# A change to a kernel

A Trainium2 kernel in raw Bass. Each change is traced through the code before it is run; then its result is given, and at the end why.

## The inputs

The reference program's inputs, by name, type and shape:

~~~text
x: float32 [32, 56, 128]
ctx_768: float32 [32, 1500, 96]
g_xattn: float32 [1]
g_ffn: float32 [1]
L0_xattn_Wq: float32 [128, 128]
L0_xattn_bq: float32 [128]
L0_xattn_Wk: float32 [96, 128]
L0_xattn_bk: float32 [128]
L0_xattn_Wv: float32 [96, 128]
L0_xattn_bv: float32 [128]
L0_xattn_Wo: float32 [128, 128]
L0_xattn_bo: float32 [128]
L0_ffn_Wg: float32 [128, 8]
L0_ffn_bg: float32 [8]
L0_ffn_W1: float32 [8, 128, 512]
L0_ffn_b1: float32 [8, 512]
L0_ffn_W2: float32 [8, 512, 128]
L0_ffn_b2: float32 [8, 128]
~~~

## The kernel

This version passes the check below. Parts that the changes do not touch are left out, as marked.

~~~python
from contextlib import ExitStack
import concourse.bass as bass
from concourse import mybir
F32 = mybir.dt.float32
F32R = mybir.dt.float32r
ALU = mybir.AluOpType
ACT = mybir.ActivationFunctionType
AX_X = mybir.AxisListType.X
P = 128
def gated_xattn_moe(nc, x, ctx, g_xattn, g_ffn, Wq, bq, Wk, bk, Wv, bv, Wo, bo,
                    Wg, bg, W1, b1, W2, b2, out):
    B, NQ, D = x.shape
    _, NK, KD = ctx.shape
    HEADS = 16
    HD = D // HEADS
    SCALE = float(HD) ** -0.5
    LN_EPS, GATE_EPS = 1e-5, 1e-12
    KT = 12
    KP = NK // KT
    HQ = HEADS * NQ
    HALF = HQ // 2
    SIDE = P // 2
    CR = KD + 1
    GT = 4
    NG = KT // GT
    CK = GT * KP
    MT = HQ // P
    MN = MT * NG
    PAIRS = HEADS // 2
    PQ = 2 * NQ
    VW = 32
    J, R = 4, 2
    TOK = B * NQ
    TT = TOK // P
    NE, HID = W1.shape[0], W1.shape[2]
    SL = HID // P
    NU = NE * SL
    CH = TOK // HALF
    TOP = 2
    GATE_STEPS = 19
    EARLY_LOADS, LATE_LOADS = 13, 6
    assert KT * KP == NK and MT * P == HQ and TT * P == TOK and CH * HALF == TOK and D == P
    with ExitStack() as stack:
        def sb(name, shape, dt=F32):
            return stack.enter_context(nc.sbuf_tensor(name, shape, dt))
        def psum(name, shape):
            return stack.enter_context(nc.psum_tensor(name, shape, F32))
        def sem(name):
            return stack.enter_context(nc.semaphore(name))
        x1_dram = nc.dram_tensor("x1_scratch", [TOK, D], F32, kind="Internal").ap()
# ... lines 51 to 88 left out
        key_h = sb("key_h", [P, KT, KP], F32R)
        keys = sb("keys", [P, 2, 2, 2, KT, KP], F32R)
        key_hl = [[keys[:, k, 0, n] for n in range(2)] for k in range(2)]
        key_h1 = [[keys[:, k, 1, n] for n in range(2)] for k in range(2)]
# ... lines 93 to 100 left out
        x_res = [sb(f"x_res{k}", [NQ, D]) for k in range(2)]
        x_bo = [sb(f"x_bo{k}", [NQ, D]) for k in range(2)]
        x1 = [sb(f"x1_{k}", [NQ, D]) for k in range(2)]
        xn = sb("xn", [NQ, D])
# ... lines 105 to 109 left out
        xn2 = sb("xn2", [NQ, D])
# ... lines 111 to 154 left out
        ln_done = [sem(f"ln{n}_done") for n in (1, 2)]
        xn_transposed = sem("xn_transposed")
        xnT_copied = sem("xnT_copied")
        q_projected = sem("q_projected")
        q_copied = sem("q_copied")
# ... lines 160 to 167 left out
        k_h_ready = sem("k_h_ready")
        k_l_ready = sem("k_l_ready")
        k_copied = sem("k_copied")
# ... lines 171 to 181 left out
        acc_copied = sem("acc_copied")
# ... lines 183 to 192 left out
        x2_l_ready = sem("x2_l_ready")
# ... lines 194 to 212 left out
        def row(v):
            return v.rearrange("(a n) -> a n", a=1)
        def column(v):
            return v.rearrange("(p a) -> p a", a=1)
        def batches(engine, main):
            main(0, 0, True, False)
            with engine.Fori(0, (B - 2) // 2) as i:
                main(2 * i + 1, 1, False, False)
                main(2 * i + 2, 0, False, False)
            main(B - 1, 1, False, True)
        def uses(b, k):
            return 16 * (b // 2) + 16 if isinstance(b, int) else 8 * (b - k) + 16
        block = stack.enter_context(nc.Block())
        @block.sync
        def _(sp):
            for b in range(2):
                sp.dma_start(x_res[b][:], x[b]).then_inc(x_res_loaded[b], 16)
                sp.dma_start(nat[b][:, :, 0:KD], ctx_v[b]).then_inc(nat_loaded[b], 16)
            def load_ctx(b, k):
                sp.wait_ge(ctx_transposed, NG * b - NG)
                sp.dma_start(nat[k][:, :, 0:KD], ctx_v[b]).then_inc(nat_loaded[k], 16)
            def copy_keys(b, k):
                sp.wait_ge(k_h_ready, NG * b + NG)
                sp.dma_start(key_h1[k][0][0:SIDE].bitcast(F32), key_h[0:SIDE].bitcast(F32)).then_inc(k_copied, 16)
                sp.dma_start(key_h1[k][1][SIDE:P].bitcast(F32), key_h[SIDE:P].bitcast(F32)).then_inc(k_copied, 16)
            def store(b, k):
                sp.wait_ge(x1_ready, b + 1)
                sp.dma_start(x1_b[b], x1[k][:]).then_inc(x1_stored[k], 16)
            def load_x(b, k):
                sp.wait_ge(x_bo_ready, b - 1)
                sp.wait_ge(ln_done[0], b - 1)
                sp.dma_start(x_res[k][:], x[b]).then_inc(x_res_loaded[k], 16)
            load_ctx(2, 0)
            copy_keys(0, 0)
            load_x(2, 0)
            sp.dma_start(w1[:], W1.rearrange("e d h -> d e h")).then_inc(w_loaded, 16)
            sp.dma_start(w2[:], W2.rearrange("e (s p) d -> p (e s) d", p=P)).then_inc(w_loaded, 16)
            load_ctx(3, 1)
            copy_keys(1, 1)
            load_x(3, 1)
            with sp.Fori(0, (B - 4) // 2) as i:
                for k in range(2):
                    load_ctx(2 * i + 4 + k, k)
                    copy_keys(2 * i + 2 + k, k)
                    store(2 * i + k, k)
                    load_x(2 * i + 4 + k, k)
            for b in (B - 2, B - 1):
                copy_keys(b, b % 2)
                store(b - 2, b % 2)
            for b in (B - 2, B - 1):
                store(b, b % 2)
            for k in range(2):
                sp.wait_ge(x1_stored[k], 16 * (B // 2))
            sp.dma_start(tok[:], x1_tok).then_inc(x1_loaded, 16)
            for n in range(4):
                sp.wait_ge(y_ready, n + 1)
                tiles = slice(4 * n, min(4 * n + 4, TT))
                sp.dma_start(out_tok[:, tiles], tok[:, tiles]).then_inc(out_stored, 16)
            sp.wait_ge(out_stored, 64)
        @block.gpsimd
        def _(pool):
# ... lines 274 to 301 left out
            def root(n, count):
                pool.wait_ge(ln_var[n], count)
                nc.gpsimd.tensor_tensor(out=var_eps[n][:], in0=mean_var[n][:, 1:2], in1=ln_eps_c[:], op=ALU.add
                                        ).then_inc(ln_eps[n], 1)
                pool.wait_ge(ln_eps[n], count)
                nc.gpsimd.tensor_tensor(out=rstd[n][:], in0=var_eps[n][:], in1=minus_half[:], op=ALU.pow
                                        ).then_inc(ln_rstd[n], 1)
            def diagonals(b, k):
                pool.wait_ge(q_copied, b + 1)
                nc.gpsimd.tensor_tensor(
                    out=q_h[k][:],
                    in0=q_full[:].rearrange("p (a q) -> p a q", a=1).to_broadcast([P, HEADS, NQ]),
                    in1=head_mask[:].rearrange("p (h a) -> p h a", a=1).to_broadcast([P, HEADS, NQ]),
                    op=ALU.mult).then_inc(q_h_ready, 1)
                pool.wait_ge(q_split, b + 1)
                for n in range(2):
                    last = nc.gpsimd.tensor_tensor(
                        out=q_lh[k][:, n],
                        in0=q_pair[:, n:n + 1, :].to_broadcast([P, HEADS // 2, NQ]),
                        in1=side_mask[:].rearrange("p (h a) -> p h a", a=1).to_broadcast([P, HEADS // 2, NQ]),
                        op=ALU.mult)
                last.then_inc(q_lh_ready, 1)
            def residual_bias(b, k, first):
                pool.wait_ge(x_res_loaded[k], uses(b, k))
                if not first:
                    pool.wait_ge(x1_ready, b - 1)
                    pool.wait_ge(x1_stored[k], uses(b, k) - 16)
                nc.gpsimd.tensor_tensor(out=x_bo[k][:], in0=x_res[k][:], in1=bo_gated[:],
                                        op=ALU.add).then_inc(x_bo_ready, 1)
# ... lines 331 to 333 left out
            for n, rows in ((0, slice(SIDE, P)), (1, slice(0, SIDE))):
                for k in range(2):
                    nc.gpsimd.memset(key_h1[k][n][rows].bitcast(F32), 1.0).then_inc(ones_ready, 1)
                pool.wait_ge(ones_ready, 4 + 2 * n)
            for k in range(2):
                nc.gpsimd.memset(val[k][:, :, :, HD * 2:VW], 1.0).then_inc(ones_ready, 1)
            pool.wait_ge(ones_ready, 8)
            pool.wait_ge(bo_ready, 1)
            residual_bias(0, 0, True)
            def main(b, k, first, last):
                if not last:
                    root(0, b + 2)
                    diagonals(b + 1, 1 - k)
                if not first:
                    root(1, b)
                if not last:
                    residual_bias(b + 1, 1 - k, first)
            batches(pool, main)
            root(1, B)
            pool.wait_ge(scored, KT * B)
            pool.wait_ge(w_loaded, 32)
            for e in range(NE):
# ... lines 356 to 360 left out
        def _(act):
            H0, H1 = slice(0, SIDE), slice(SIDE, P)
            for dst, src in ((wk_rows[0:KD, :], Wk), (wk_rows[KD:CR, :], row(bk)),
# ... lines 364 to 368 left out
                             (bo_b[:], row(bo).to_broadcast([NQ, D]))):
                act.dma_start(dst, src).then_inc(early_loaded, 16)
            for dst, src in ((wo[:], Wo), (wg[:], Wg), (bg_b[:], row(bg).to_broadcast([P, NE])),
                             (b1_rows[:], b1.rearrange("e (s p) -> (e s) p", p=P)),
                             (b2_r[0:NE, :], b2), (b2_r[NE:2 * NE, :], b2)):
                act.dma_start(dst, src).then_inc(late_loaded, 16)
            def ctx_high(b, g):
                act.wait_ge(ctx_transposed, NG * b + g + 1)
                nc.scalar.activation(ctx_h[:, GT * g:GT * g + GT, :],
                                     prep_ps[0:CR, g % 2, 0:CK].rearrange("c (t p) -> c t p", p=KP),
                                     ACT.Copy).then_inc(ctx_h_ready, 1)
            def key_high(b, k, g, first):
                act.wait_ge(k_projected, NG * b + g + 1)
                if g == 0 and not first:
                    act.wait_ge(k_copied, 32 * b)
                src = prep_ps[:, 1 - g % 2, 0:CK].rearrange("c (t p) -> c t p", p=KP)
                tiles = slice(GT * g, GT * g + GT)
                nc.scalar.activation(key_h[:, tiles], src, ACT.Copy)
                nc.scalar.activation(key_hl[k][0][H0, tiles], src[H0], ACT.Copy)
                nc.scalar.activation(key_hl[k][1][H1, tiles], src[H1], ACT.Copy).then_inc(k_h_ready, 1)
            def copy_xnT(b):
                act.wait_ge(xn_transposed, b + 1)
                nc.scalar.activation(xnT[:], misc_ps[:, 0:NQ], ACT.Copy).then_inc(xnT_copied, 1)
            def copy_q(b):
                act.wait_ge(q_projected, b + 1)
                if not (isinstance(b, int) and b == 0):
                    act.wait_ge(q_lh_ready, b)
                nc.scalar.activation(q_pair[:], misc_ps[:, P + NQ:P + 2 * NQ].rearrange("p (a q) -> p a q", a=1)
                                     .to_broadcast([P, 2, NQ]), ACT.Identity, bias=bq_c[:, 1:2])
                nc.scalar.activation(q_full[:], misc_ps[:, P:P + NQ], ACT.Identity, bias=bq_c[:, 0:1]
                                     ).then_inc(q_copied, 1)
            def copy_row(b, k):
                act.wait_ge(max_row_done, b + 1)
                nc.scalar.activation(q_h[k][SIDE:SIDE + 1, 0:HEADS // 2, :],
                                     prep_ps[0:1, 0, 0:HALF].rearrange("a (h q) -> a h q", q=NQ),
                                     ACT.Copy).then_inc(max_row_half0, 1)
            def values(b, k, g):
                act.wait_ge(val_done, NG * b + g + 1)
                nc.scalar.activation(val[k][:, GT * g:GT * g + GT, :, 0:2 * HD],
                                     misc_ps[0:KP, :].rearrange("k (t p d) -> k t p d", t=GT, d=2 * HD),
                                     ACT.Copy).then_inc(val_copied, 1)
            def finish_acc(b):
                act.wait_ge(pv_done, KT * b + KT)
                nc.scalar.activation(acc[:].rearrange("p r a q -> p (r a q)"), pv_ps[:, 0:R * PQ],
                                     ACT.Copy).then_inc(acc_copied, 1)
            def finish_heads(b):
                act.wait_ge(heads_transposed, b + 1)
                nc.scalar.activation(headsT[:], misc_ps[:, 0:NQ], ACT.Copy).then_inc(headsT_copied, 1)
            def tokens_high(b):
                act.wait_ge(x2_transposed, b + 1)
                nc.scalar.activation(x2_h[:, bass.ds(b * NQ, NQ)], misc_ps[:, 0:NQ], ACT.Copy
                                     ).then_inc(x2_h_ready, 1)
# ... lines 421 to 424 left out
            copy_q(0)
            ctx_high(0, 2)
            for g in range(NG):
                key_high(0, 0, g, True)
            nc.scalar.activation(gate_tanh[:], gate_in[:], ACT.Tanh).then_inc(tanh_ready, 1)
            for g in range(NG):
                values(0, 0, g)
            act.wait_ge(b1_transposed, 1)
            nc.scalar.activation(b1_c[:], misc_ps[:, 0:NU], ACT.Copy).then_inc(xnT_copied, 1)
            copy_row(0, 0)
            def main(b, k, first, last):
                c, m = b + 1, 1 - k
                for t in range(KT):
                    act.wait_ge(scored, KT * b + t + 1)
                    if not (first and t < 2):
                        act.wait_ge(pv_done, KT * b + t - 1)
                    nc.scalar.activation(prob[t % 2][:].rearrange("p (n q) -> p n q", n=2),
                                         scores_ps[0:KP, t % 2, :, 0:HALF], ACT.Exp,
                                         scale=SCALE).then_inc(exp_done, 1)
                    if t == 0 and not first:
                        finish_acc(b - 1)
                    if not last:
                        if t == 0:
                            ctx_high(c, 0)
                            ctx_high(c, 1)
                        if t == 1:
                            ctx_high(c, 2)
                            copy_xnT(c)
                        if t == 2:
                            key_high(c, m, 0, False)
                            copy_q(c)
                            key_high(c, m, 1, False)
                        if t == 3:
                            key_high(c, m, 2, False)
                    if t == 4 and not first:
                        finish_heads(b - 1)
                    if not last and 6 <= t <= 8:
                        values(c, m, t - 6)
                    if t == 10 and not first:
                        tokens_high(b - 1)
                if not last:
                    copy_row(c, m)
            batches(act, main)
            finish_acc(B - 1)
            finish_heads(B - 1)
# ... lines 470 to 472 left out
            with act.Fori(0, CH) as n:
# ... lines 474 to 480 left out
                nc.scalar.activation(sumT[:, bass.ds(n * HALF, HALF)], pv_ps[:, 0:HALF],
                                     ACT.Copy).then_inc(sum_copied, 1)
        @block.vector
        def _(dve):
            H0, H1 = slice(0, SIDE), slice(SIDE, P)
            def norm_stats(n, src, b):
                nc.vector.bn_stats(stats[n][:], src).then_inc(ln_stats[n], 1)
                dve.wait_ge(ln_stats[n], b + 1)
            def norm_var(n):
                nc.vector.bn_aggr(mean_var[n][:], stats[n][:]).then_inc(ln_var[n], 1)
            def norm_apply(n, dst, src, b):
                dve.wait_ge(ln_rstd[n], b + 1)
                nc.vector.tensor_scalar(dst, src, mean_var[n][:, 0:1], rstd[n][:], ALU.subtract, ALU.mult
                                        ).then_inc(ln_done[n], 1)
            def ctx_low(b, g):
                dve.wait_ge(ctx_h_ready, NG * b + g + 1)
                nc.vector.tensor_tensor(ctx_l[:, GT * g:GT * g + GT, :],
                                        prep_ps[0:CR, g % 2, 0:CK].rearrange("c (t p) -> c t p", p=KP),
                                        ctx_h[:, GT * g:GT * g + GT, :].bitcast(F32),
                                        ALU.subtract).then_inc(ctx_l_ready, 1)
            def key_low(b, k, g):
                dve.wait_ge(k_h_ready, NG * b + g + 1)
                src = prep_ps[:, 1 - g % 2, 0:CK].rearrange("c (t p) -> c t p", p=KP)
                tiles = slice(GT * g, GT * g + GT)
                nc.vector.tensor_tensor(key_hl[k][0][H1, tiles], src[H0], key_h[H0, tiles].bitcast(F32), ALU.subtract)
                nc.vector.tensor_tensor(key_hl[k][1][H0, tiles], src[H1], key_h[H1, tiles].bitcast(F32), ALU.subtract
                                        ).then_inc(k_l_ready, 1)
            def split_q(b):
                dve.wait_ge(q_copied, b + 1)
                nc.vector.tensor_copy(q_round[:], q_full[:]).then_inc(q_rounded, 1)
                dve.wait_ge(q_rounded, b + 1)
                nc.vector.tensor_tensor(q_pair[H0, 0, :], q_full[H0], q_round[H0].bitcast(F32), ALU.subtract)
                nc.vector.tensor_tensor(q_pair[H1, 1, :], q_full[H1], q_round[H1].bitcast(F32), ALU.subtract
                                        ).then_inc(q_split, 1)
            def reduce_chunk(b, n):
                dve.wait_ge(max_scored, MN * b + n + 1)
                nc.vector.reduce_max(part_max[:, n // NG, n % NG:n % NG + 1], prep_ps[:, n % 2, 0:CK],
                                     AX_X).then_inc(max_reduced, 1)
            def negate_max(b):
                dve.wait_ge(max_reduced, MN * (b + 1))
                nc.vector.tensor_reduce(neg_max[:], part_max[:], AX_X, ALU.max, negate=True).then_inc(neg_max_ready, 1)
            def copy_row(b, k):
                dve.wait_ge(max_row_done, b + 1)
                nc.vector.tensor_copy(q_h[k][0:1, HEADS // 2:, :],
                                      prep_ps[0:1, 1, 0:HALF].rearrange("a (h q) -> a h q", q=NQ)
                                      ).then_inc(max_row_half1, 1)
            def normalise(b):
                v = misc_ps[0:NQ, :].rearrange("q (r a j w) -> q r a j w", r=R, a=2, j=J)
                dve.wait_ge(acc_transposed, b + 1)
                nc.vector.reciprocal(den_inv[:].rearrange("q (n a) -> q n a", a=1),
                                     misc_ps[0:NQ, :].rearrange("q (n w) -> q n w", w=VW)[:, :, 2 * HD:2 * HD + 1]
                                     ).then_inc(den_ready, 1)
                dve.wait_ge(den_ready, b + 1)
                for a in range(2):
                    for r in range(R):
                        o = heads[:].rearrange("q (r j a d) -> q r a j d", r=R, j=J, a=2)[:, r, a]
                        d = den_inv[:].rearrange("q (r a j w) -> q r a j w", r=R, a=2, w=1)[:, r, a]
                        ins = nc.vector.tensor_tensor(o, v[:, r, a, :, HD * a:HD * a + HD],
                                                      d.to_broadcast([NQ, J, HD]), ALU.mult)
                ins.then_inc(heads_ready, 1)
            def residual(b, k):
                dve.wait_ge(projected, b + 1)
                dve.wait_ge(x_bo_ready, b + 1)
                nc.vector.scalar_tensor_tensor(out=x1[k][:], in0=misc_ps[0:NQ, 0:D], scalar=gate_tanh[0:NQ, 0:1],
                                               in1=x_bo[k][:], op0=ALU.mult, op1=ALU.add).then_inc(x1_ready, 1)
                dve.wait_ge(x1_ready, b + 1)
                norm_stats(1, x1[k][:], b)
            def tokens_low(b):
                dve.wait_ge(x2_h_ready, b + 1)
                cols = bass.ds(b * NQ, NQ)
                nc.vector.tensor_tensor(x2_l[:, cols], misc_ps[:, 0:NQ], x2_h[:, cols].bitcast(F32), ALU.subtract
                                        ).then_inc(x2_l_ready, 1)
            def load_stats(b, k):
                dve.wait_ge(x_res_loaded[k], uses(b, k))
                norm_stats(0, x_res[k][:], b)
# ... lines 556 to 570 left out
            for n in range(MN):
                reduce_chunk(0, n)
            negate_max(0)
            dve.wait_ge(tanh_ready, 1)
            nc.vector.tensor_scalar(bo_gated[:], bo_b[:], gate_tanh[0:NQ, 0:1], None, ALU.mult).then_inc(bo_ready, 1)
            copy_row(0, 0)
            dve.wait_ge(late_loaded, LATE_LOADS * 16)
            nc.vector.tensor_copy(expert_pick[:], sumT[0:2 * NE, 0:NE * P].rearrange("g (e p) -> g e p", e=NE)
                                  ).then_inc(weights_split, 1)
            nc.vector.tensor_copy(wg_h[:], wg[:]).then_inc(weights_split, 1)
            nc.vector.tensor_copy(b2_h[:], b2_r[:]).then_inc(weights_split, 1)
            dve.wait_ge(weights_split, 7)
            nc.vector.tensor_tensor(wg_l[:], wg[:], wg_h[:].bitcast(F32), ALU.subtract).then_inc(weights_split, 1)
            nc.vector.tensor_tensor(b2_l[:], b2_r[:], b2_h[:].bitcast(F32), ALU.subtract).then_inc(weights_split, 1)
            def main(b, k, first, last):
                c, m = b + 1, 1 - k
                for t in range(KT):
                    if not last:
                        if t == 0:
                            load_stats(c, m)
                            ctx_low(c, 0)
                            norm_var(0)
                            ctx_low(c, 1)
                            norm_apply(0, xn[:], x_res[m][:], c)
                        if t == 1:
                            ctx_low(c, 2)
                        if t == 2:
                            key_low(c, m, 0)
                            split_q(c)
                            key_low(c, m, 1)
                        if t == 3:
                            key_low(c, m, 2)
                    if not first:
                        if t == 3:
                            normalise(b - 1)
                        if t == 5:
                            residual(b - 1, 1 - k)
                            if last:
                                norm_var(1)
                        if t == 8:
                            norm_apply(1, xn2[:], x1[1 - k][:], b - 1)
                    if not last and 4 <= t <= 10:
                        for n in range(NG):
                            reduce_chunk(c, NG * (t - 4) + n)
                            if t == 5 and n == 0 and not first:
                                norm_var(1)
                    if not first and t == 10:
                        tokens_low(b - 1)
                if not last:
                    negate_max(c)
                    copy_row(c, m)
            batches(dve, main)
            normalise(B - 1)
            residual(B - 1, 1)
# ... lines 625 to 628 left out
            def step(ins):
                steps[0] += 1
                ins.then_inc(gate_step, 1)
                dve.wait_ge(gate_step, steps[0])
            def over_experts(v):
                return v.rearrange("p (t a) -> p t a", a=1).to_broadcast([P, TT, NE])
# ... lines 635 to 687 left out
        def _(pe):
            mm = nc.tensor.matmul
            def ctx_transpose(b, k, g, first):
                if g == 0:
                    pe.wait_ge(nat_loaded[k], uses(b, k))
                    if not first:
                        pe.wait_ge(max_row_half0, b)
                if g == 1 and not first:
                    pe.wait_ge(max_row_half1, b)
                if g == 2:
                    pe.wait_ge(ctx_l_ready, NG * b + 1)
                for t in range(GT):
                    last = nc.tensor.transpose(prep_ps[0:CR, g % 2, t * KP:(t + 1) * KP],
                                               nat[k][:, GT * g + t, :], ident[0:KP, 0:KP])
                last.then_inc(ctx_transposed, 1)
            def transpose_xn(b):
                nc.tensor.transpose(misc_ps[:, 0:NQ], xn[:], ident[0:NQ, 0:NQ]).then_inc(xn_transposed, 1)
            def project_q(b):
                pe.wait_ge(xnT_copied, b + 1 + (0 if isinstance(b, int) and b == 0 else 1))
                for n in range(2):
                    last = mm(misc_ps[:, P + n * NQ:P + (n + 1) * NQ], wq[:, n, :], xnT[:], start=True, stop=True)
                last.then_inc(q_projected, 1)
            def project_keys(b, g):
                if g == 0:
                    pe.wait_ge(ctx_l_ready, NG * b + 2)
                elif g == 1:
                    pe.wait_ge(ctx_l_ready, NG * b + 3)
                else:
                    pe.wait_ge(k_l_ready, NG * b + 1)
                o = prep_ps[:, 1 - g % 2, 0:CK]
                high, low = (v[:, GT * g:GT * g + GT, :] for v in (ctx_h, ctx_l))
                mm(o, wk_h[:], high, start=True, stop=False)
                mm(o, wk_l[:], high, start=False, stop=False)
                mm(o, wk_h[:], low, start=False, stop=True).then_inc(k_projected, 1)
            def make_values(b, g, first):
                if g == 0:
                    if not first:
                        pe.wait_ge(x1_ready, b - 1)
                else:
                    pe.wait_ge(val_copied, NG * b + g)
                for t in range(GT):
                    o = misc_ps[0:KP, t * D:(t + 1) * D]
                    mm(o, ctx_h[:, GT * g + t, :], wv_h[:], start=True, stop=False)
                    mm(o, ctx_h[:, GT * g + t, :], wv_l[:], start=False, stop=False)
                    last = mm(o, ctx_l[:, GT * g + t, :], wv_h[:], start=False, stop=True)
                last.then_inc(val_done, 1)
            def max_chunk(b, k, n):
                if n == 0:
                    pe.wait_ge(q_h_ready, b + 1)
                    pe.wait_ge(k_l_ready, NG * b + 2)
                elif n == 1:
                    pe.wait_ge(k_l_ready, NG * b + 3)
                else:
                    pe.wait_ge(max_reduced, MN * b + n - 1)
                g = n % NG
                mm(prep_ps[:, n % 2, 0:CK], q_h[k][:].rearrange("p h q -> p (h q)")[:, n // NG * P:(n // NG + 1) * P],
                   key_h[:, GT * g:GT * g + GT, :], start=True, stop=True).then_inc(max_scored, 1)
            def max_row(b):
                pe.wait_ge(neg_max_ready, b + 1)
                for j in range(MT):
                    for lo, hi in (((0, P),) if j != MT // 2 else ((0, SIDE), (SIDE, P))):
                        half, col = divmod(j * P + lo, HALF)
                        last = nc.tensor.transpose(prep_ps[0:1, half, col:col + hi - lo],
                                                   neg_max[lo:hi, j:j + 1], ident[lo:hi, lo:hi])
                last.then_inc(max_row_done, 1)
            def score_half(b, k, t, n, first):
                if t == 0 and n == 0:
                    pe.wait_ge(k_copied, 32 * b + 32)
                    pe.wait_ge(q_lh_ready, b + 1)
                    pe.wait_ge(max_row_half0, b + 1)
                if t == 0 and n == 1:
                    pe.wait_ge(max_row_half1, b + 1)
                if n == 0 and not (first and t < 2):
                    pe.wait_ge(exp_done, KT * b + t - 1)
                o = scores_ps[0:KP, t % 2, n, 0:HALF]
                mm(o, key_hl[k][n][:, t, :], q_lh[k][:, n].rearrange("p h q -> p (h q)"), start=True, stop=False)
                last = mm(o, key_h1[k][n][:, t, :],
                          q_h[k][:].rearrange("p h q -> p (h q)")[:, n * HALF:(n + 1) * HALF],
                          start=False, stop=True)
                if n == 1:
                    last.then_inc(scored, 1)
            def value_tile(b, k, t, first):
                pe.wait_ge(exp_done, KT * b + t + 1)
                if t == 0:
                    pe.wait_ge(val_copied, NG * b + NG)
                    if not first:
                        pe.wait_ge(acc_copied, b)
                for r in range(R):
                    for j in range(J):
                        p = J * r + j
                        last = mm(pv_ps[VW * j:VW * j + VW, r * PQ:(r + 1) * PQ], val[k][:, t, p, :],
                                  prob[t % 2][:, p * PQ:(p + 1) * PQ], start=(t == 0 and r == 0), stop=(t == KT - 1),
                                  skip_group_check=True)
                last.then_inc(pv_done, 1)
            def transpose_acc(b):
                for r in range(R):
                    for a in range(2):
                        n = 2 * r + a
                        last = nc.tensor.transpose(misc_ps[0:NQ, n * P:(n + 1) * P], acc[:, r, a, :], ident[:])
                last.then_inc(acc_transposed, 1)
            def transpose_heads(b):
                nc.tensor.transpose(misc_ps[:, 0:NQ], heads[:], ident[0:NQ, 0:NQ]).then_inc(heads_transposed, 1)
            def project(b):
                pe.wait_ge(headsT_copied, b + 1)
                mm(misc_ps[0:NQ, 0:D], headsT[:], wo[:], start=True, stop=True).then_inc(projected, 1)
            def transpose_x2(b):
                nc.tensor.transpose(misc_ps[:, 0:NQ], xn2[:], ident[0:NQ, 0:NQ]).then_inc(x2_transposed, 1)
# ... lines 795 to 804 left out
            for g in range(NG):
                project_keys(0, g)
            pe.wait_ge(q_copied, 1)
            for n in range(MN):
                if n < NG:
# ... lines 810 to 813 left out
            nc.tensor.transpose(misc_ps[:, 0:NU], b1_rows[:], ident[0:NU, 0:NU]).then_inc(b1_transposed, 1)
            max_row(0)
            pe.wait_ge(ones_ready, 8)
            def main(b, k, first, last):
                c, m = b + 1, 1 - k
                for t in range(KT):
                    maxima = not last and 4 <= t <= 10
                    if t == 0 and not first:
                        value_tile(b - 1, m, KT - 1, False)
                    score_half(b, k, t, 0, first)
                    if maxima:
                        max_chunk(c, m, NG * (t - 4))
                    score_half(b, k, t, 1, first)
                    if maxima:
                        max_chunk(c, m, NG * (t - 4) + 1)
                    if t == 1 and not last:
                        pe.wait_ge(ln_done[0], c + 1)
                        pe.wait_ge(xnT_copied, b + 2)
                    if not last:
                        if t == 0:
                            ctx_transpose(c, m, 0, False)
                            ctx_transpose(c, m, 1, False)
                        if t == 1:
                            ctx_transpose(c, m, 2, False)
                            transpose_xn(c)
                        if t == 2:
                            project_q(c)
                            project_keys(c, 0)
                            project_keys(c, 1)
                        if t == 3:
                            project_keys(c, 2)
                    if not first and t in (3, 4, 10):
                        if t == 3:
                            pe.wait_ge(acc_copied, b)
                            if not last:
                                pe.wait_ge(q_copied, c + 1)
                        if t == 4:
                            pe.wait_ge(heads_ready, b)
                        if t == 10:
                            pe.wait_ge(ln_done[1], b)
                            if not last:
                                pe.wait_ge(val_copied, NG * c + NG)
                    if t >= 1:
                        value_tile(b, k, t - 1, first)
                    if not first:
                        if t == 3:
                            transpose_acc(b - 1)
                        if t == 4:
                            transpose_heads(b - 1)
                        if t == 5:
                            project(b - 1)
                        if t == 10:
                            transpose_x2(b - 1)
                    if not last and 6 <= t <= 8:
                        make_values(c, t - 6, first)
                    if maxima:
                        max_chunk(c, m, NG * (t - 4) + 2)
                    if t == KT - 1 and not last:
                        max_row(c)
            batches(pe, main)
            value_tile(B - 1, 1, KT - 1, False)
            pe.wait_ge(acc_copied, B)
            pe.wait_ge(x2_l_ready, B - 1)
            transpose_acc(B - 1)
            pe.wait_ge(heads_ready, B)
            transpose_heads(B - 1)
            project(B - 1)
            pe.wait_ge(ln_done[1], B)
            transpose_x2(B - 1)
            pe.wait_ge(x2_l_ready, B)
            pe.wait_ge(weights_split, 9)
            for t in range(TT):
# ... lines 886 to 904 left out
                def hidden(u):
                    e, s = u // SL, u % SL
                    o = scores_ps[:, (u % 4) // 2, u % 2, 0:HALF]
                    wh = w1_h[:, e, s * P:(s + 1) * P]
                    mm(o, wh, x2_h[:, tokens], start=True, stop=False)
                    mm(o, wh, x2_l[:, tokens], start=False, stop=False)
                    mm(o, w1_l[:, e, s * P:(s + 1) * P], x2_h[:, tokens], start=False, stop=True
                       ).then_inc(hidden_done, 1)
                def accumulate(u):
                    mm(pv_ps[:, 0:HALF], w2[:, u, :], gated[:, u % 3, :], start=False, stop=(u == NU - 1)
                       ).then_inc(summed, 1)
# ... lines 916 to 943 left out
_INS = ['x', 'ctx_768', 'g_xattn', 'g_ffn', 'L0_xattn_Wq', 'L0_xattn_bq', 'L0_xattn_Wk', 'L0_xattn_bk',
        'L0_xattn_Wv', 'L0_xattn_bv', 'L0_xattn_Wo', 'L0_xattn_bo', 'L0_ffn_Wg', 'L0_ffn_bg', 'L0_ffn_W1',
        'L0_ffn_b1', 'L0_ffn_W2', 'L0_ffn_b2']
_OUT = ((32, 56, 128), 'float32')
def kernel(**inputs):
# ... lines 949 to 954 left out
    for name in _INS:
        a = _np.ascontiguousarray(inputs[name])
        arrays[f"in_{name}_dram"] = a
        args.append(nc.dram_tensor(f"in_{name}_dram", a.shape, _mybir.dt.from_np(a.dtype), kind="ExternalInput").ap())
    shape, dtype = _OUT
    out = nc.dram_tensor("out_0_dram", shape, _mybir.dt.from_np(_np.dtype(dtype)), kind="ExternalOutput").ap()
# ... lines 961 to 964 left out
~~~

## The check

Each version is built for the chip and then run in the instruction-level simulator with its race detector on. The run must end, and the outputs must be finite and agree with the reference within bounds. A version can fail by a data race, a semaphore race, a deadlock, NaN or inf, wrong values, a read of memory that it has not written, or a refusal by the build. The simulator fills memory that was never written with NaN and refuses most reads of bytes that still belong to an earlier tile.

## Change 1, to the kernel above

~~~diff
--- before.py
+++ after.py
@@ -215,11 +215,14 @@
         def column(v):
             return v.rearrange("(p a) -> p a", a=1)
         def batches(engine, main):
-            main(0, 0, True, False)
-            with engine.Fori(0, (B - 2) // 2) as i:
-                main(2 * i + 1, 1, False, False)
-                main(2 * i + 2, 0, False, False)
-            main(B - 1, 1, False, True)
+            main(0, 0, 2)
+            with engine.Fori(0, (B - 4) // 2) as i:
+                main(2 * i + 1, 1, 2)
+                main(2 * i + 2, 0, 2)
+            for b in range(B - 3, B):
+                main(b, b % 2, min(2, B - 1 - b))
+        def is_first(b):
+            return isinstance(b, int) and b == 0
         def uses(b, k):
             return 16 * (b // 2) + 16 if isinstance(b, int) else 8 * (b - k) + 16
         block = stack.enter_context(nc.Block())
@@ -233,8 +236,10 @@
                 sp.dma_start(nat[k][:, :, 0:KD], ctx_v[b]).then_inc(nat_loaded[k], 16)
             def copy_keys(b, k):
                 sp.wait_ge(k_h_ready, NG * b + NG)
-                sp.dma_start(key_h1[k][0][0:SIDE].bitcast(F32), key_h[0:SIDE].bitcast(F32)).then_inc(k_copied, 16)
-                sp.dma_start(key_h1[k][1][SIDE:P].bitcast(F32), key_h[SIDE:P].bitcast(F32)).then_inc(k_copied, 16)
+                for n, rows in ((0, slice(0, SIDE)), (1, slice(SIDE, P))):
+                    sp.dma_start(keys[rows, k, :, n].bitcast(F32),
+                                 key_h[rows].bitcast(F32).rearrange("p (a t) n -> p a t n", a=1)
+                                 .to_broadcast([SIDE, 2, KT, KP])).then_inc(k_copied, 16)
             def store(b, k):
                 sp.wait_ge(x1_ready, b + 1)
                 sp.dma_start(x1_b[b], x1[k][:]).then_inc(x1_stored[k], 16)
@@ -242,25 +247,28 @@
                 sp.wait_ge(x_bo_ready, b - 1)
                 sp.wait_ge(ln_done[0], b - 1)
                 sp.dma_start(x_res[k][:], x[b]).then_inc(x_res_loaded[k], 16)
+            def main(b, k, ahead, more):
+                c, m = b + 1, 1 - k
+                if more:
+                    load_ctx(b + 3, m)
+                if ahead >= 1:
+                    copy_keys(c, m)
+                if not is_first(b):
+                    store(b - 1, m)
+                if more:
+                    load_x(b + 3, m)
             load_ctx(2, 0)
             copy_keys(0, 0)
             load_x(2, 0)
+            main(0, 0, 2, True)
             sp.dma_start(w1[:], W1.rearrange("e d h -> d e h")).then_inc(w_loaded, 16)
             sp.dma_start(w2[:], W2.rearrange("e (s p) d -> p (e s) d", p=P)).then_inc(w_loaded, 16)
-            load_ctx(3, 1)
-            copy_keys(1, 1)
-            load_x(3, 1)
             with sp.Fori(0, (B - 4) // 2) as i:
-                for k in range(2):
-                    load_ctx(2 * i + 4 + k, k)
-                    copy_keys(2 * i + 2 + k, k)
-                    store(2 * i + k, k)
-                    load_x(2 * i + 4 + k, k)
-            for b in (B - 2, B - 1):
-                copy_keys(b, b % 2)
-                store(b - 2, b % 2)
-            for b in (B - 2, B - 1):
-                store(b, b % 2)
+                main(2 * i + 1, 1, 2, True)
+                main(2 * i + 2, 0, 2, True)
+            for b in range(B - 3, B):
+                main(b, b % 2, min(2, B - 1 - b), False)
+            store(B - 1, 1)
             for k in range(2):
                 sp.wait_ge(x1_stored[k], 16 * (B // 2))
             sp.dma_start(tok[:], x1_tok).then_inc(x1_loaded, 16)
@@ -338,16 +346,18 @@
             for k in range(2):
                 nc.gpsimd.memset(val[k][:, :, :, HD * 2:VW], 1.0).then_inc(ones_ready, 1)
             pool.wait_ge(ones_ready, 8)
+            root(0, 2)
             pool.wait_ge(bo_ready, 1)
             residual_bias(0, 0, True)
-            def main(b, k, first, last):
-                if not last:
-                    root(0, b + 2)
+            def main(b, k, ahead):
+                if ahead >= 1:
                     diagonals(b + 1, 1 - k)
-                if not first:
+                if not is_first(b):
                     root(1, b)
-                if not last:
-                    residual_bias(b + 1, 1 - k, first)
+                if ahead >= 1:
+                    residual_bias(b + 1, 1 - k, is_first(b))
+                if ahead >= 2:
+                    root(0, b + 3)
             batches(pool, main)
             root(1, B)
             pool.wait_ge(scored, KT * B)
@@ -377,21 +387,19 @@
                 nc.scalar.activation(ctx_h[:, GT * g:GT * g + GT, :],
                                      prep_ps[0:CR, g % 2, 0:CK].rearrange("c (t p) -> c t p", p=KP),
                                      ACT.Copy).then_inc(ctx_h_ready, 1)
-            def key_high(b, k, g, first):
+            def key_high(b, g, first):
                 act.wait_ge(k_projected, NG * b + g + 1)
                 if g == 0 and not first:
                     act.wait_ge(k_copied, 32 * b)
                 src = prep_ps[:, 1 - g % 2, 0:CK].rearrange("c (t p) -> c t p", p=KP)
                 tiles = slice(GT * g, GT * g + GT)
-                nc.scalar.activation(key_h[:, tiles], src, ACT.Copy)
-                nc.scalar.activation(key_hl[k][0][H0, tiles], src[H0], ACT.Copy)
-                nc.scalar.activation(key_hl[k][1][H1, tiles], src[H1], ACT.Copy).then_inc(k_h_ready, 1)
+                nc.scalar.activation(key_h[:, tiles], src, ACT.Copy).then_inc(k_h_ready, 1)
             def copy_xnT(b):
                 act.wait_ge(xn_transposed, b + 1)
                 nc.scalar.activation(xnT[:], misc_ps[:, 0:NQ], ACT.Copy).then_inc(xnT_copied, 1)
             def copy_q(b):
                 act.wait_ge(q_projected, b + 1)
-                if not (isinstance(b, int) and b == 0):
+                if not is_first(b):
                     act.wait_ge(q_lh_ready, b)
                 nc.scalar.activation(q_pair[:], misc_ps[:, P + NQ:P + 2 * NQ].rearrange("p (a q) -> p a q", a=1)
                                      .to_broadcast([P, 2, NQ]), ACT.Identity, bias=bq_c[:, 1:2])
@@ -425,15 +433,18 @@
             copy_q(0)
             ctx_high(0, 2)
             for g in range(NG):
-                key_high(0, 0, g, True)
+                key_high(0, g, True)
             nc.scalar.activation(gate_tanh[:], gate_in[:], ACT.Tanh).then_inc(tanh_ready, 1)
             for g in range(NG):
                 values(0, 0, g)
             act.wait_ge(b1_transposed, 1)
             nc.scalar.activation(b1_c[:], misc_ps[:, 0:NU], ACT.Copy).then_inc(xnT_copied, 1)
             copy_row(0, 0)
-            def main(b, k, first, last):
-                c, m = b + 1, 1 - k
+            for g in range(NG):
+                ctx_high(1, g)
+            copy_xnT(1)
+            def main(b, k, ahead):
+                c, m, first = b + 1, 1 - k, is_first(b)
                 for t in range(KT):
                     act.wait_ge(scored, KT * b + t + 1)
                     if not (first and t < 2):
@@ -443,27 +454,28 @@
                                          scale=SCALE).then_inc(exp_done, 1)
                     if t == 0 and not first:
                         finish_acc(b - 1)
-                    if not last:
+                    if ahead >= 1:
                         if t == 0:
-                            ctx_high(c, 0)
-                            ctx_high(c, 1)
+                            key_high(c, 0, False)
+                            copy_q(c)
+                            key_high(c, 1, False)
                         if t == 1:
-                            ctx_high(c, 2)
-                            copy_xnT(c)
-                        if t == 2:
-                            key_high(c, m, 0, False)
-                            copy_q(c)
-                            key_high(c, m, 1, False)
-                        if t == 3:
-                            key_high(c, m, 2, False)
-                    if t == 4 and not first:
+                            key_high(c, 2, False)
+                    if t == 3 and not first:
                         finish_heads(b - 1)
-                    if not last and 6 <= t <= 8:
-                        values(c, m, t - 6)
-                    if t == 10 and not first:
+                    if ahead >= 1 and 5 <= t <= 7:
+                        values(c, m, t - 5)
+                    if t == 8 and not first:
                         tokens_high(b - 1)
-                if not last:
-                    copy_row(c, m)
+                    if ahead >= 1 and t == 9:
+                        copy_row(c, m)
+                    if ahead >= 2:
+                        if t == 10:
+                            ctx_high(b + 2, 0)
+                            ctx_high(b + 2, 1)
+                        if t == 11:
+                            ctx_high(b + 2, 2)
+                            copy_xnT(b + 2)
             batches(act, main)
             finish_acc(B - 1)
             finish_heads(B - 1)
@@ -571,9 +583,14 @@
             for n in range(MN):
                 reduce_chunk(0, n)
             negate_max(0)
+            load_stats(1, 1)
+            norm_var(0)
+            norm_apply(0, xn[:], x_res[1][:], 1)
             dve.wait_ge(tanh_ready, 1)
             nc.vector.tensor_scalar(bo_gated[:], bo_b[:], gate_tanh[0:NQ, 0:1], None, ALU.mult).then_inc(bo_ready, 1)
             copy_row(0, 0)
+            for g in range(NG):
+                ctx_low(1, g)
             dve.wait_ge(late_loaded, LATE_LOADS * 16)
             nc.vector.tensor_copy(expert_pick[:], sumT[0:2 * NE, 0:NE * P].rearrange("g (e p) -> g e p", e=NE)
                                   ).then_inc(weights_split, 1)
@@ -582,43 +599,46 @@
             dve.wait_ge(weights_split, 7)
             nc.vector.tensor_tensor(wg_l[:], wg[:], wg_h[:].bitcast(F32), ALU.subtract).then_inc(weights_split, 1)
             nc.vector.tensor_tensor(b2_l[:], b2_r[:], b2_h[:].bitcast(F32), ALU.subtract).then_inc(weights_split, 1)
-            def main(b, k, first, last):
-                c, m = b + 1, 1 - k
+            def main(b, k, ahead):
+                c, m, first = b + 1, 1 - k, is_first(b)
                 for t in range(KT):
-                    if not last:
+                    if ahead >= 1:
                         if t == 0:
-                            load_stats(c, m)
-                            ctx_low(c, 0)
-                            norm_var(0)
-                            ctx_low(c, 1)
-                            norm_apply(0, xn[:], x_res[m][:], c)
-                        if t == 1:
-                            ctx_low(c, 2)
-                        if t == 2:
                             key_low(c, m, 0)
                             split_q(c)
                             key_low(c, m, 1)
-                        if t == 3:
+                        if t == 1:
                             key_low(c, m, 2)
                     if not first:
                         if t == 3:
                             normalise(b - 1)
                         if t == 5:
-                            residual(b - 1, 1 - k)
-                            if last:
+                            residual(b - 1, m)
+                            if ahead == 0:
                                 norm_var(1)
-                        if t == 8:
-                            norm_apply(1, xn2[:], x1[1 - k][:], b - 1)
-                    if not last and 4 <= t <= 10:
+                        if t == 7:
+                            norm_apply(1, xn2[:], x1[m][:], b - 1)
+                    if ahead >= 1 and 2 <= t <= 8:
                         for n in range(NG):
-                            reduce_chunk(c, NG * (t - 4) + n)
+                            reduce_chunk(c, NG * (t - 2) + n)
                             if t == 5 and n == 0 and not first:
                                 norm_var(1)
-                    if not first and t == 10:
+                    if ahead >= 1 and t == 8:
+                        negate_max(c)
+                    if not first and t == 9:
                         tokens_low(b - 1)
-                if not last:
-                    negate_max(c)
-                    copy_row(c, m)
+                    if ahead >= 2 and t == 9:
+                        load_stats(b + 2, k)
+                    if ahead >= 1 and t == 9:
+                        copy_row(c, m)
+                    if ahead >= 2:
+                        if t == 10:
+                            norm_var(0)
+                            ctx_low(b + 2, 0)
+                            norm_apply(0, xn[:], x_res[k][:], b + 2)
+                            ctx_low(b + 2, 1)
+                        if t == 11:
+                            ctx_low(b + 2, 2)
             batches(dve, main)
             normalise(B - 1)
             residual(B - 1, 1)
@@ -703,7 +723,7 @@
             def transpose_xn(b):
                 nc.tensor.transpose(misc_ps[:, 0:NQ], xn[:], ident[0:NQ, 0:NQ]).then_inc(xn_transposed, 1)
             def project_q(b):
-                pe.wait_ge(xnT_copied, b + 1 + (0 if isinstance(b, int) and b == 0 else 1))
+                pe.wait_ge(xnT_copied, 1 if is_first(b) else b + 2)
                 for n in range(2):
                     last = mm(misc_ps[:, P + n * NQ:P + (n + 1) * NQ], wq[:, n, :], xnT[:], start=True, stop=True)
                 last.then_inc(q_projected, 1)
@@ -814,62 +834,69 @@
             nc.tensor.transpose(misc_ps[:, 0:NU], b1_rows[:], ident[0:NU, 0:NU]).then_inc(b1_transposed, 1)
             max_row(0)
             pe.wait_ge(ones_ready, 8)
-            def main(b, k, first, last):
-                c, m = b + 1, 1 - k
+            for g in range(NG):
+                ctx_transpose(1, 1, g, False)
+                if g == 1:
+                    pe.wait_ge(xnT_copied, 2)
+                    pe.wait_ge(ln_done[0], 2)
+            transpose_xn(1)
+            def main(b, k, ahead):
+                c, m, first = b + 1, 1 - k, is_first(b)
                 for t in range(KT):
-                    maxima = not last and 4 <= t <= 10
+                    maxima = ahead >= 1 and 2 <= t <= 8
                     if t == 0 and not first:
                         value_tile(b - 1, m, KT - 1, False)
                     score_half(b, k, t, 0, first)
                     if maxima:
-                        max_chunk(c, m, NG * (t - 4))
+                        max_chunk(c, m, NG * (t - 2))
                     score_half(b, k, t, 1, first)
                     if maxima:
-                        max_chunk(c, m, NG * (t - 4) + 1)
-                    if t == 1 and not last:
-                        pe.wait_ge(ln_done[0], c + 1)
-                        pe.wait_ge(xnT_copied, b + 2)
-                    if not last:
-                        if t == 0:
-                            ctx_transpose(c, m, 0, False)
-                            ctx_transpose(c, m, 1, False)
-                        if t == 1:
-                            ctx_transpose(c, m, 2, False)
-                            transpose_xn(c)
+                        max_chunk(c, m, NG * (t - 2) + 1)
+                    if ahead >= 1 and t == 0:
+                        project_keys(c, 0)
+                        project_q(c)
+                        project_keys(c, 1)
+                    if ahead >= 1 and t == 1:
+                        project_keys(c, 2)
+                    if not first:
                         if t == 2:
-                            project_q(c)
-                            project_keys(c, 0)
-                            project_keys(c, 1)
+                            pe.wait_ge(acc_copied, b)
+                            if ahead >= 1:
+                                pe.wait_ge(q_copied, c + 1)
                         if t == 3:
-                            project_keys(c, 2)
-                    if not first and t in (3, 4, 10):
-                        if t == 3:
-                            pe.wait_ge(acc_copied, b)
-                            if not last:
-                                pe.wait_ge(q_copied, c + 1)
-                        if t == 4:
                             pe.wait_ge(heads_ready, b)
-                        if t == 10:
+                        if t == 8:
                             pe.wait_ge(ln_done[1], b)
-                            if not last:
+                            if ahead >= 1:
                                 pe.wait_ge(val_copied, NG * c + NG)
+                        if t == 11:
+                            pe.wait_ge(x2_l_ready, b)
+                    if ahead >= 2 and t == 11:
+                        pe.wait_ge(ln_done[0], b + 3)
                     if t >= 1:
                         value_tile(b, k, t - 1, first)
                     if not first:
+                        if t == 2:
+                            transpose_acc(b - 1)
                         if t == 3:
-                            transpose_acc(b - 1)
+                            transpose_heads(b - 1)
                         if t == 4:
-                            transpose_heads(b - 1)
-                        if t == 5:
                             project(b - 1)
+                        if t == 8:
+                            transpose_x2(b - 1)
+                    if ahead >= 1 and 5 <= t <= 7:
+                        make_values(c, t - 5, first)
+                    if maxima:
+                        max_chunk(c, m, NG * (t - 2) + 2)
+                    if ahead >= 1 and t == 9:
+                        max_row(c)
+                    if ahead >= 2:
                         if t == 10:
-                            transpose_x2(b - 1)
-                    if not last and 6 <= t <= 8:
-                        make_values(c, t - 6, first)
-                    if maxima:
-                        max_chunk(c, m, NG * (t - 4) + 2)
-                    if t == KT - 1 and not last:
-                        max_row(c)
+                            ctx_transpose(b + 2, k, 0, False)
+                            ctx_transpose(b + 2, k, 1, False)
+                        if t == 11:
+                            ctx_transpose(b + 2, k, 2, False)
+                            transpose_xn(b + 2)
             batches(pe, main)
             value_tile(B - 1, 1, KT - 1, False)
             pe.wait_ge(acc_copied, B)
~~~

### Trace

1. The diff, hunk by hunk.
- `batches`: arguments become `(b, k, ahead)`; trips `(B - 4) // 2`; three tail calls; `is_first` is new.
- `copy_keys`: two DMAs now write `keys[rows, k, :, n]`, so `key_hl` highs as well as `key_h1`; semaphore `k_copied`.
- SP order: `main(b, k, ahead, more)`; the `w1`/`w2` loads come after `main(0)`.
- Pool: `root(0, 2)` in the prologue; `root(0, b + 3)` at the end of `main`.
- ACT: `key_high` writes only `key_h`; context work for `b+2` at t=10, 11; keys at t=0, 1; values at 5..7; `copy_row` at t=9.
- DVE: layer norm 1 of batch 1 and `ctx_low(1, g)` in the prologue; steps moved to match.
- PE: `ctx_transpose`/`transpose_xn` for batch 1 in the prologue, for `b+2` at t=10, 11; projections at t=0, 1; maxima at 2..8; `max_row` at 9; the `misc_ps` steps move earlier.

2. Trip counts. B=32: `main(0)`, then 14 trips for 1..28, then 29, 30, 31 with `ahead` 2, 1, 0. SP loads `b+3`: 3 at b=0, 4..31 in the loop, none after. Copies reach batch 31 at b=30. Stores are `b-1`, up to 30, then `store(B - 1, 1)`. Parities: `(b+3)%2 = m` and `(b+2)%2 = k`, as passed. `uses(b + 2, k)` with b=2i+1, k=1 gives 16(i+1)+16, the count of that slot's loads. Every batch is visited once.

3. Does the DMA write the right bytes? `keys` is `[P, 2, 2, 2, KT, KP]` indexed (k, hl/h1, n). `keys[rows, k, :, n]` is `[64, 2, KT, KP]`, the `hl` and `h1` blocks of the same n. For n=0, rows 0..63 of `key_hl[k][0]` were the removed ACT copy of `src[H0]`, rounded as `key_h` is. The n=1 case is alike with H1. The source repeats through step 0, which a DMA source may do; the destination names each element once, and partitions stay in dim 0. DVE's `key_low` writes the opposite halves (`key_hl[k][0][H1]`), and the ones rows of `key_h1` lie outside `rows`. The bytes are disjoint and equal to the old ones.

4. Who orders these DMA writes? Reader: `score_half` at t=0 has `pe.wait_ge(k_copied, 32 * b + 32)`, the full count of both DMAs. Could the next pair fill that count? The next `k_h_ready` needs `key_high(c, 0)`, which waits `act.wait_ge(k_copied, 32 * b)` with b=c, so pairs never overlap. Overwrite of `keys[m]` while batch b-1 is scored? `key_high(c)` follows `act.wait_ge(scored, KT * b + 1)`; PE matmuls complete in program order, as the Trainium skill's TensorE page states, so batch b-1's scores have ended. The low halves are covered by `k_l_ready`, waited in `max_chunk`. Closed in both directions.

5. `prep_ps`, banks 0 and 1, in `main(b)`. At t=0 `project_keys(c, 0)` takes bank 1 after `ctx_l_ready` NG*c+2, when bank 1's ACT and DVE reads are over; g=1 takes bank 0 after +3; g=2 takes bank 1 after `k_l_ready` NG*c+1. `max_chunk` 0 takes bank 0 after `k_l_ready` +2 and chunk 1 takes bank 1 after +3; later chunks wait for reduction of n-2. `max_row` waits for all reductions through `neg_max_ready`. At t=10 `ctx_transpose(b + 2, k, 0)` waits `max_row_half0 >= b+2`, and `copy_row(b+1)` is precisely increment b+2; g=1 uses `max_row_half1` likewise; g=2 waits for `ctx_low(b+2, 0)`. ACT and DVE never meet in one bank: each low waits for its high, and the two row copies use different banks. No collision is left here.

6. `misc_ps`, one bank. Sequence: `transpose_xn(c)` at t=11 of the preceding trip, `project_q` at 0 (waits `xnT_copied` c+2), `transpose_acc` at 2 (waits `q_copied` c+1), `transpose_heads` at 3 (`heads_ready`), `project` at 4 (`headsT_copied`), `make_values` at 5 (`x1_ready` b), `transpose_x2` at 8 (`val_copied` NG*c+NG), `transpose_xn(b+2)` at 11 (`x2_l_ready` b). Each names the last reader of its predecessor.
For b=0 the t=8 wait is skipped. Can `transpose_xn(2)` meet ACT's `values(1, 1, 2)`? That runs at ACT t=7; PE at t=10 waits `max_row_half0 >= 2`, which ACT raises at t=9, and ScalarE is strict FIFO. At b=0, `make_values(1, 0, True)` follows `max_chunk`'s wait on `q_h_ready` 2, which follows `q_copied` 2.

7. `xnT_copied` counts batch 0 as 1, `b1_c` as 2, batch 1 as 3, batch n as n+2. The prologue's `pe.wait_ge(xnT_copied, 2)` precedes `transpose_xn(1)`; `project_q(1)` waits 3. These agree.

8. Reuse of context and norm buffers. `ctx_high(b+2)` rewrites `ctx_h` after `ctx_transposed`, issued by PE after `make_values(c)`; `ctx_low` follows. `xnT` is rewritten after `transpose_xn(b+2)`, later on PE than `project_q(c)`. `xn` is rewritten at DVE t=10, after DVE waited on batch c's maxima, which follow `transpose_xn(c)` on PE. `rstd[0]` is rewritten after `ln_var[0]` b+3, which comes behind the preceding `norm_apply`. `x_res[m]` is reloaded after `ln_done[0]` and `x_bo_ready` reach b+2, both its readers. `val[m]` at ACT t=5 follows the last value tile of b-1 through `pv_done`.

9. `q_h[m]` is rewritten by `diagonals(c)` after `q_copied` c+1, which ACT raises after `scored` KT*b+1; the last scores of b-1 are past. `key_h` is overwritten after `k_projected` for c, behind batch b's maxima and lows, and after its copies.

10. Prologue for a cycle. DVE: `norm_var(0)` for batch 1, then `norm_apply` waits `ln_rstd[0]` 2; Pool gives it in `root(0, 2)`, placed before `bo_ready`, which DVE raises later. ACT's tanh does not depend on them. PE: `ctx_transpose(1)` waits both row copies, which need only `max_row(0)`; g=2 waits `ctx_low(1, 0)`, which DVE runs after `copy_row(0, 0)` without waiting for `late_loaded`. Lines 331 to 333, 556 to 570 and 795 to 813 are left out, so their starts are not traced.

11. A middle trip for a cycle. PE t=1 `project_keys(c, 2)` needs ACT and DVE t=0 only. PE t=2 chunk 1 needs ACT t=1 `key_high(c, 2)`, released by scores at t=1. PE t=3 waits `heads_ready`: DVE does `normalise` before that step's reductions, and `max_chunk` 4 needs only chunks 0..2. PE t=5 `make_values` waits `x1_ready` b, done first at DVE t=5. PE t=8 waits `ln_done[1]`: `norm_var(1)` at DVE t=5, `root(1, b)` on Pool after `diagonals`, applied at t=7. PE t=11 waits `ln_done[0]` b+3: DVE t=10 needs `ctx_high(b+2, 0)` from ACT t=10 and `root(0, b + 3)`. Before that root Pool waits `x1_stored` of b-1, which SP issues after `copy_keys(c)`, itself ready at t=1. ACT's exp at t=11 needs `pv_done` KT*b+10, issued at PE t=10.

12. SP order. `main(b)` waits in turn for batch b+1 transposed (preceding trip), keys at t=1, `x1_ready` b at t=5, then `x_bo_ready` b+2 and `ln_done[0]` b+2. The `x` of b+2, needed at DVE t=9, was loaded in SP `main(b-1)`. The weight loads after `main(0)` wait for nothing later than Pool's first trip; the printed wait on `w_loaded` is after all batches.

13. Tail. b=30, `ahead`=1: no context for 32. b=31: `norm_var(1)` at t=5 and Pool's `root(1, 31)` serve `norm_apply` at t=7; the epilogue's `x2_l_ready` B-1 is met by `tokens_low(30)` at t=9. No unmatched wait remains.

14. Weighing. No fault was found in the printed lines. The riskiest new access is the DMA into `key_hl`, closed by `pe.wait_ge(k_copied, 32 * b + 32)` for readers and by the `scored` wait ahead of `key_high` for the overwrite. The unseen prologue lines keep some doubt. The forecast is a pass.

Verdict before the run: it passes the check (chance of passing: 85 in 100).

### Result

The version passed the check.

## Why change 1 passed

A near version deadlocked:

~~~text
DeadlockException: Deadlock detected!
simulate(): machine quiescent with 29 timeline(s) still parked — deadlock:
  core 0 I-1178: parked on SemWait { wait: SyncWait { sync_type: semaphore, id: 124, ant_name: Some("ln1_rstd"), wait_mode: sem_ge_imm, wait_value: Some(2), wait_reg: None }, receive_overhead_ns: 7 }
  core 0 I-2197: parked on SemWait { wait: SyncWait { sync_type: semaphore, id: 148, ant_name: Some("max_row_half1"), wait_mode: sem_ge_imm, wait_value: Some(1), wait_reg: None }, receive_overhead_ns: 29 }
[cut]
~~~

From that version to this one:

~~~diff
--- before.py
+++ after.py
@@ -347,7 +347,7 @@
                 nc.gpsimd.memset(val[k][:, :, :, HD * 2:VW], 1.0).then_inc(ones_ready, 1)
             pool.wait_ge(ones_ready, 8)
+            root(0, 2)
             pool.wait_ge(bo_ready, 1)
             residual_bias(0, 0, True)
-            root(0, 2)
             def main(b, k, ahead):
                 if ahead >= 1:
~~~

The riskiest point is the prologue's new layer norm of batch 1. DVE runs `norm_apply(0, xn[:], x_res[1][:], 1)` before its instruction that ends `.then_inc(bo_ready, 1)`, so it stops on `dve.wait_ge(ln_rstd[n], b + 1)` for 2. The only printed source of that second count is Pool's `root(0, 2)`. Here it stands before `pool.wait_ge(bo_ready, 1)`, so Pool supplies the value without needing anything DVE issues later.

The near version put `root(0, 2)` after `residual_bias(0, 0, True)`, behind that wait. Pool then needed `bo_ready` from DVE, and DVE needed `ln_rstd[0]` from Pool: a cycle. The message agrees: one wait is on `ln1_rstd` for 2, which by its value is DVE's. Another is on `max_row_half1` for 1, likely PE's in `ctx_transpose(1, 1, 1, False)`, because DVE's `copy_row(0, 0)` stands behind the blocked `norm_apply`. The Pool wait is not among the lines left after the cut.

The deciding rule comes from the code: each engine here meets its waits in program order, so two engines must not each hold the other's increment behind their own wait. The passing run shows that the moved copies into `keys` and the reordered `misc_ps` steps raised no error in the simulator; on a chip, not run.

The trace in hindsight. Step 10 decided it: "placed before `bo_ready`, which DVE raises later" is the exact order the near version broke.

The same step is false where it says the row copies "need only `max_row(0)`". DVE's `copy_row(0, 0)` also stands behind the `ln_rstd[0]` wait for 2 and `tanh_ready`, and ACT's behind `values` and `b1_transposed`; the near version's `max_row_half1` wait shows it.

Step 10 also lists lines 795 to 813 as left out, though lines 805 to 809 among them are printed.

Steps 7 and 10 rested in part on left-out prologue lines; the pass settles for the simulator that they held no deadlock.

To carry over. When work for the next batch is hoisted into a prologue, list each engine's waits in order and check that no helper engine's reply sits behind a wait that the requesting engine satisfies only later.
